# A change to a kernel

A Trainium2 kernel in raw Bass. Each change is traced through the code before it is run; then its result is given, and at the end why.

## The inputs

From the reference program:

~~~python
kernel_name = 'mk_gnn_preln_d1_gnn_r8_573406'
_drawn_inputs = setup_inputs
def setup_inputs(seed: int=0):
    np.random.seed(seed)
    _w = jnp.asarray
    def _rec_inputs():
        import jax
        import jax.numpy as jnp
        _gk = jax.random.key(seed)
        x = -0.000202 + 1 * jax.random.normal(jax.random.fold_in(_gk, 1), (6250, 128), jnp.float32)
        src = jax.random.randint(jax.random.fold_in(_gk, 2), (200000,), 0, 6250, jnp.int32)
        dst = jnp.minimum((6250 * jax.random.uniform(jax.random.fold_in(_gk, 3), (200000,)) ** 2.0).astype(jnp.int32), 49999)
        _o = jnp.argsort(dst, stable=True)
        src = src[_o]
        dst = dst[_o]
        edge_attr_128 = -5.16925e-05 + 1.00005 * jax.random.normal(jax.random.fold_in(_gk, 12), (200000, 128), jnp.float32)
        return (x, src, dst, edge_attr_128)
    x, src, dst, edge_attr_128 = _rec_inputs()
    def _L0_gnn_setup():
        import jax, jax.numpy as jnp
        import numpy as np
        C = 128
        N_NODES = 6250
        N_EDGES = 100000
        BN_EPS = 1e-05
        def batchnorm(h, w, b):
            mu = jnp.mean(h, axis=0)
            var = jnp.mean((h - mu) ** 2, axis=0)
            return (h - mu) * jax.lax.rsqrt(var + BN_EPS) * w + b
        key = jax.random.key(seed)
        ks = jax.random.split(key, 10)
        lim1 = 1.0 / np.sqrt(2 * C)
        lim2 = 1.0 / np.sqrt(2 * C)
        return {'x': jax.random.normal(ks[0], (N_NODES, C), dtype=jnp.float32), 'edge_index': jax.random.randint(ks[1], (2, N_EDGES), 0, N_NODES), 'edge_attr': jax.random.normal(ks[2], (N_EDGES, C), dtype=jnp.float32), 'u': jax.random.normal(ks[3], (256, C), dtype=jnp.float32), 'batch': jax.random.randint(ks[4], (N_NODES,), 0, 256), 'w1': jax.random.uniform(ks[5], (C, 2 * C), jnp.float32, -lim1, lim1), 'b1': jax.random.uniform(ks[6], (C,), jnp.float32, -lim1, lim1), 'bn1_w': jnp.ones((C,), jnp.float32), 'bn1_b': jnp.zeros((C,), jnp.float32), 'w2': jax.random.uniform(ks[7], (C, 2 * C), jnp.float32, -lim2, lim2), 'b2': jax.random.uniform(ks[8], (C,), jnp.float32, -lim2, lim2), 'bn2_w': jnp.ones((C,), jnp.float32), 'bn2_b': jnp.zeros((C,), jnp.float32)}
    _L0_gnn_all = _L0_gnn_setup()
    _L0_gnn_in = {k: v for k, v in _L0_gnn_all.items() if k in ('u', 'w1', 'b1', 'bn1_w', 'bn1_b', 'w2', 'b2', 'bn2_w', 'bn2_b')}
    del _L0_gnn_all
    return {'x': x, 'src': src, 'dst': dst, 'edge_attr_128': edge_attr_128, 'L0_gnn_u': _L0_gnn_in['u'], 'L0_gnn_w1': _L0_gnn_in['w1'], 'L0_gnn_b1': _L0_gnn_in['b1'], 'L0_gnn_bn1_w': _L0_gnn_in['bn1_w'], 'L0_gnn_bn1_b': _L0_gnn_in['bn1_b'], 'L0_gnn_w2': _L0_gnn_in['w2'], 'L0_gnn_b2': _L0_gnn_in['b2'], 'L0_gnn_bn2_w': _L0_gnn_in['bn2_w'], 'L0_gnn_bn2_b': _L0_gnn_in['bn2_b']}
def setup_inputs(seed=0):
    import zlib
    import numpy as np
    out = dict(_drawn_inputs(seed))
    spreads = {'L0_gnn_bn1_w': (1.0, 0.586),
     'L0_gnn_bn1_b': (0.0, 0.8),
     'L0_gnn_bn2_w': (1.0, 0.2),
     'L0_gnn_bn2_b': (0.0, 0.1)}
    factors = {'L0_gnn_b1': 8.0, 'L0_gnn_b2': 8.0}
    for name, (base, spread) in spreads.items():
        noise = np.random.default_rng([zlib.crc32(name.encode()), seed]).standard_normal(out[name].shape)
        drawn = base * np.exp(spread * noise) if base else spread * noise
        out[name] = jnp.asarray(drawn.astype(out[name].dtype))
    for name, factor in factors.items():
        out[name] = (out[name] * factor).astype(out[name].dtype)
    return out
~~~

## The kernel

This version passes the check below. Parts that the changes do not touch are left out, as marked.

~~~python
from contextlib import ExitStack
import concourse.bass as bass
from concourse import mybir
F32 = mybir.dt.float32
F32R = mybir.dt.float32r
BF16 = mybir.dt.bfloat16
I16 = mybir.dt.int16
I32 = mybir.dt.int32
U32 = mybir.dt.uint32
ALU = mybir.AluOpType
ACT = mybir.ActivationFunctionType
AX_X = mybir.AxisListType.X
ds = bass.ds
P = 128
K = 4
GE = P * K
U = 12
H = 3
CU = U // H
EB = 6
NPS = 3
PU = U // 2
WIN = 48
HALF = 64
BANK = 512
LN_EPS = 1e-5
# ... lines 27 to 34 stand in the diff
    if isinstance(value, int) and value <= 0:
        return
    eng.wait_ge(sem, value)
# ... lines 38 to 41 left out
def gnn_kernel(nc, x, src, dst, edge_attr, w1, b1, bn1_w, bn1_b, w2, b2, bn2_w, bn2_b, out):
    N, C = x.shape
    E = edge_attr.shape[0]
    assert C == P
    NT = -(-N // P)
    NP = NT * P
    N_LAST = N - (NT - 1) * P
    LTURNS = NT // LT
    assert LTURNS * LT == NT
    FULL = E // GE
# ... lines 52 to 54 left out
    LOOPED = TURNS * U
    TAIL_ROWS = (E - FULL * GE) // K
    assert 0 < TAIL_ROWS < P and FULL * GE + TAIL_ROWS * K == E
    GROUPS = FULL + 1
# ... lines 59 to 61 left out
    SPLIT_STEPS = 2 * LTURNS
    PICKED = range(SPLIT_STEPS + GAP, LOOPED, GAP)
    REGULAR = GROUPS - len(PICKED)
    assert FULL not in PICKED and PICKED[-1] < LOOPED
    X_TILES = 2
    X_TURNS = (NT - 1) // X_TILES
    assert X_TURNS * X_TILES == NT - 1 and 1 + X_TURNS < TURNS
    def picked_to(n):
# ... lines 70 to 75 stand in the diff
    ROW_CHUNKS = 8
    ROW_BATCH = P // (2 * ROW_CHUNKS)
    ROW_K = K - 1
    BY_ROWS = [next(n for n in range((f + 1) * ROW_CHUNKS * H + 8, GROUPS) if n not in PICKED)
               for f in range(FULL // H // ROW_CHUNKS - 1)]
    assert BY_ROWS[-1] < LOOPED
    def rows_of(n):
        return P if n < FULL else TAIL_ROWS
    CHUNKS = FULL // H
    SWIN = BANK
    NWIN = -(-N // SWIN)
    TABLE = max(NWIN * SWIN, N + WIN)
    PARTS = TURNS - 1
    COLS = -(-N // PARTS)
    assert PARTS <= P and PARTS * COLS <= TABLE and 2 * COLS <= GROUPS * K
# ... lines 91 to 94 left out
    assert TURNS3 * U3 == CHF and TURNS3 >= 3
    CH_TAIL = N - CHF * CH
    assert CH_TAIL <= P
    p_dram = nc.dram_tensor("p_table", [NP, C], F32, kind="Internal").ap()
# ... lines 99 to 104 stand in the diff
            return ctx.enter_context(nc.sbuf_tensor(name, shape, dt))
        def sb_over(name, base, shape, dt):
            return nc.alloc_sbuf_tensor_at(name, shape, dt, offset=base)
        def next_base():
            return -(-nc.sbuf_base // 32) * 32
        def sem(name):
            return ctx.enter_context(nc.semaphore(name))
        ps = ctx.enter_context(nc.psum_tensor("ps", [P, 8, BANK], F32))
        ident = sb("ident", [P, P])
        ones_bf = sb("ones_bf", [P, P], BF16)
# ... lines 115 to 120 left out
        src_all = w_all[:, :, :].rearrange("p a b -> p (a b)").bitcast(I32)
        wT = sb("wT", [P, 4, C])
        vecs = sb("vecs", [P, 6])
        x_base = next_base()
        x_sb = sb("x_sb", [P, NT, C])
        hT = sb("hT", [P, NP])
        agg_base = next_base()
        agg = sb("agg", [P, 2, TABLE])
        agg_flat = agg[:, :, :].rearrange("p a n -> p (a n)")
# ... lines 130 to 141 stand in the diff
        IB = BLK * GE
        assert 5 * IB <= 2 * TABLE
        raw = [agg_flat[:, i * IB:(i + 1) * IB] for i in range(5)]
# ... lines 145 to 147 left out
        dmin = sb("dmin", [P, BLK])
        dmax = sb("dmax", [P, BLK])
        dspan = sb("dspan", [P, BLK])
        dspan1 = sb("dspan1", [P, 1])
        span_all = sb("span_all", [1, 1])
        base_i = sb("base_i", [P, BLK], I32)
        edge_buf = sb("edge_buf", [P, 2 * EB + U + 4, GE])
        e_buf = edge_buf[:, 0:EB, :]
        z_buf = edge_buf[:, EB:2 * EB, :]
        g_buf = edge_buf[:, 2 * EB:2 * EB + U, :]
        t_buf = edge_buf[:, 2 * EB + U:, :]
        zi_buf = edge_buf[:, 0:U, :]
        f_buf = g_buf[:, 0:6, :]
        m_buf = g_buf[:, 6:12, :]
        hot_bf = sb("hot_bf", [P, NPS, K, WIN], BF16)
        hot_base = next_base()
# ... lines 164 to 172 stand in the diff
        bias_1 = sb("bias_1", [P, 2])
        minus_w = sb("minus_w", [P, 2])
        src_space = src_idx[:, :, :].rearrange("p g k -> p (g k)").bitcast(F32)
        cnt_part, inv_part = [src_space[0:PARTS, i * COLS:(i + 1) * COLS] for i in range(2)]
        bn_mv = sb("bn_mv", [P, 2])
        bn_k = sb("bn_k", [P, 5])
        stats2 = sb("stats2", [P, CHF + 1, 6])
        bn2_mv = sb("bn2_mv", [P, 2])
        bn2_k = sb("bn2_k", [P, 5])
# ... lines 182 to 224 left out
        g_in = [sem(f"g_in{s}") for s in range(U)]
        row_idx_in = [sem(f"row_idx_in{b}") for b in range(2)]
        rows_in = [sem(f"rows_in{b}") for b in range(2)]
        e_turned = sem("e_turned")
# ... lines 229 to 235 stand in the diff
        high_masked = sem("high_masked")
# ... lines 237 to 247 stand in the diff
        cnt_hot = sem("cnt_hot")
        cnt_ready = sem("cnt_ready")
        cnt_added = sem("cnt_added")
# ... lines 251 to 291 left out
        e_full = edge_attr[0:FULL * GE, :].rearrange("(g p k) c -> p g (k c)", p=P, k=K)
        e_tail = edge_attr[FULL * GE:E, :].rearrange("(p k) c -> p (k c)", k=K)
        out_full = out[0:CHF * CH, :].rearrange("(n t p) c -> p n t c", p=P, t=CH // P)
        def count(it, s):
            return it * U + s
# ... lines 297 to 306 stand in the diff
        turn_bank = [ps[:, U3 + b, :] for b in range(U3)]
        def edge_turns(eng, turn):
            turn(0, U)
            with eng.Fori(1, TURNS) as it:
                turn(it, U)
            turn(TURNS, SHORT)
        def scale_tiles(eng, it, tiles, scale):
            eng.wait_ge(ln_ready, it + 1)
            wait(eng, x_turned, it - 1)
# ... lines 316 to 318 left out
        def load_indices(eng, raw_idx, ids, landed):
            b0 = (BLK - 1) * P * GE
            eng.dma_start(raw_idx[:, 0:BLK - 1, :], ids[0:b0].rearrange("(j g e) -> g j e", g=P, e=GE)).then_inc(landed, 16)
            eng.dma_start(raw_idx[0:B_ROWS, BLK - 1, :], ids[b0:FULL * GE].rearrange("(g e) -> g e", e=GE)).then_inc(landed, 16)
            eng.dma_start(raw_idx[B_ROWS:B_ROWS + 1, BLK - 1, 0:TAIL_E],
                          ids[FULL * GE:E].rearrange("(g e) -> g e", g=1)).then_inc(landed, 16)
            eng.dma_start(raw_idx[B_ROWS:B_ROWS + 1, BLK - 1, TAIL_E:GE],
                          ids[FULL * GE:FULL * GE + GE - TAIL_E].rearrange("(g e) -> g e", g=1)).then_inc(landed, 16)
# ... lines 327 to 335 left out
        def _(sp):
# ... lines 337 to 350 left out
            for it in range(LTURNS):
                sp.wait_ge(p_kept, it + 1)
                sp.dma_start(p_view[:, it, :, :], x_sb[:, it * LT:(it + 1) * LT, :]).then_inc(p_out, 16)
            sp.wait_ge(x_turned, LTURNS)
            def load_edges(c):
                half = c % 2
# ... lines 357 to 363 stand in the diff
                z_complete(c * H + H)
                sp.dma_start(z_dram[c, :, :], z_buf[:, half * H:(half + 1) * H, :].rearrange("p a b -> p (a b)")).then_inc(z_out[half], 16)
            def load_bases():
# ... lines 367 to 370 left out
            def load_sources(j):
                n = PICKED[j]
                wait(sp, src_ready, j)
                sp.dma_start(src_all, src[n * GE:(n + 1) * GE].partition_broadcast(P)).then_inc(src_row_in, 16)
            row_src = src[0:FULL * GE].rearrange("(g p k) -> g k p", p=P, k=K)
            def load_row_indices(f):
                sp.dma_start(row_idx[:, f % 2, :], row_src[BY_ROWS[f]:BY_ROWS[f] + 1, ROW_K, :],
                             allow_slow_non_contiguous=True).then_inc(row_idx_in[f % 2], 16)
            def fetch_rows(c, half):
                f, part = divmod(c - 2, ROW_CHUNKS)
                if not 0 <= f < len(BY_ROWS):
                    return
                first = (part * 2 + half) * ROW_BATCH
                if first == 0:
# ... lines 385 to 391 stand in the diff
                for i, node in enumerate(nodes):
                    p = first + i
                    sp.dma_start(win_rows[p:p + 1, f % 2, :], p_dram[ds(node, 1), :]).then_inc(rows_in[f % 2], 16)
                if part == ROW_CHUNKS - 1 and half == 1 and f + 2 < len(BY_ROWS):
# ... lines 396 to 398 left out
            for c in range(CHUNKS):
                load_edges(c)
                fetch_rows(c, 0)
                if c == 1:
# ... lines 403 to 408 stand in the diff
                if c >= 2:
                    store_z(c - 2)
                fetch_rows(c, 1)
            sp.wait_ge(e_turned, FULL - H)
            sp.dma_start(e_buf[0:TAIL_ROWS, 0, :], e_tail).then_inc(e_in[0], 16)
            store_z(CHUNKS - 2)
            def store_rest():
                store_z(CHUNKS - 1)
                z_complete(GROUPS)
                sp.dma_start(z_dram[CHUNKS, :, 0:TAIL_E], z_buf[:, 0, 0:TAIL_E]).then_inc(z_out[0], 16)
# ... lines 419 to 421 left out
            def load_z(it, c):
                if isinstance(it, int) and it == 0 and c == 0:
                    sp.wait_ge(e_turned, GROUPS)
                    for landed in z_out:
                        sp.wait_ge(landed, 16 * U)
                if isinstance(it, int) and it == 0 and c == 2:
                    store_rest()
                    all_z_stored()
                    sp.wait_ge(z_counted, GROUPS)
                wait(sp, lin_ready, (it - 1) * PU + -(-(c * H + H) // 2))
                sp.dma_start(zi_buf[:, c * H:(c + 1) * H, :].rearrange("p a b -> p (a b)"),
                             z_dram[ds(it * CU + c, 1), :, :].rearrange("n p f -> (n p) f")).then_inc(z_in[c], 16)
            def invert_counts():
                sp.dma_start(cnt_dram.rearrange("(o n) -> o n", o=1), agg[0:1, 1, 0:PARTS * COLS]).then_inc(cnt_out, 16)
# ... lines 436 to 439 left out
            def take_inverse(n):
                sp.dma_start(agg[:, 1, ds(n * COLS, COLS)], inv_dram[ds(n * COLS, COLS)].partition_broadcast(P)).then_inc(inv_in, 16)
            def turn_c(it, groups):
# ... lines 443 to 447 left out
                if isinstance(it, int) and it == 0:
                    sp.wait_ge(cnt_added, GROUPS + 1)
# ... lines 450 to 456 left out
            with sp.If(wide < WIN):
                turn_c(0, U)
                sp.wait_ge(q_ready, PICKED[-1] + 1)
                with sp.Fori(1, 1 + X_TURNS) as it:
                    turn_c(it, U)
                    load_x_again((it - 1) * X_TILES, X_TILES)
                load_x_end()
                with sp.Fori(1 + X_TURNS, TURNS) as it:
                    turn_c(it, U)
                turn_c(TURNS, SHORT)
                sp.wait_ge(lin_ready, (TURNS - 1) * PU + -(-(SHORT + 1) // 2))
                sp.dma_start(zi_buf[:, SHORT, 0:TAIL_E], z_dram[CHUNKS, :, 0:TAIL_E]).then_inc(z_in[SHORT // H], 16)
            with sp.Else():
                sp.wait_ge(q_ready, PICKED[-1] + 1)
# ... lines 471 to 476 stand in the diff
                with sp.Fori(0, CHUNKS) as n:
                    for s in range(H):
                        sp.wait_ge(slow_elu, n * H + s + 1)
                        sp.dma_start(e_buf[:, 0, :], z_dram[ds(n, 1), :, s * GE:(s + 1) * GE].rearrange("n p f -> (n p) f")).then_inc(slow_in, 16)
                sp.wait_ge(slow_elu, FULL + 1)
                sp.dma_start(e_buf[:, 0, 0:TAIL_E], z_dram[CHUNKS, :, 0:TAIL_E]).then_inc(slow_in, 16)
                sp.wait_ge(slow_added, GROUPS * NWIN + 1)
# ... lines 484 to 487 left out
            def store_res(it, s):
                wait(sp, res_ready, it * U3 + s + 1)
                sp.dma_start(out_full[:, ds(it * U3 + s, 1), :, :].rearrange("p n t c -> p (n t) c"),
                             res_buf[:, s, :].rearrange("p (t c) -> p t c", c=C)).then_inc(res_out[s], 16)
# ... lines 492 to 495 left out
            sp.dma_start(out[CHF * CH:N, :], res_buf[0:CH_TAIL, 0, 0:C]).then_inc(res_out[0], 16)
# ... lines 497 to 500 left out
        def _(pool):
            pool.memset(src_raw[:, BLK - 1, :], 0).then_inc(idx_cleared, 1)
            pool.memset(dst_raw[:, BLK - 1, :], 0).then_inc(idx_cleared, 1)
            pool.memset(x_sb[:, NT - 1, :], 0.0).then_inc(x_cleared, 1)
            pool.memset(ident[:, :], 0.0).then_inc(ident_zero, 1)
# ... lines 506 to 516 left out
            for i in range(LTURNS):
                tiles = slice(i * LT, (i + 1) * LT)
                pool.wait_ge(ln_step, (i + 1) * LT)
                pool.tensor_tensor(rstd[:, tiles], ln_mv[:, tiles, 1], ln_eps[:, :], ALU.add).then_inc(ln_root, 1)
# ... lines 521 to 526 left out
            def gather(n):
                r = regular_to(n)
                rows = rows_of(n)
                for k in range(ROW_K if n in BY_ROWS else K):
# ... lines 531 to 534 left out
                    ).then_inc(g_in[r % U], 16)
            pool.wait_ge(idx_kept, 1)
            pool.wait_ge(p_out, 16 * LTURNS)
            for n in range(GROUPS):
                if n in PICKED:
                    continue
                r = regular_to(n)
# ... lines 542 to 548 stand in the diff
            pool.wait_ge(bn_step, 2)
            pool.tensor_tensor(bn_k[:, 0:1], bn_k[:, 0:1], minus_half[:, 0:1], ALU.pow).then_inc(bn_step, 1)
            def line(it, q, groups, cols):
                m = it * PU + q
                for c in sorted({2 * q // H, (2 * q + groups - 1) // H}):
                    pool.wait_ge(z_in[c], 16 * (it + 1))
                wait(pool, lin_turned, m - NPS + 1)
            def line_now(it, q, groups, cols):
                f = q % NPS * 2
                pool.tensor_scalar(f_buf[:, f:f + 2, :].rearrange("p a b -> p (a b)")[:, 0:cols],
                                   zi_buf[:, 2 * q:2 * q + 2, :].rearrange("p a b -> p (a b)")[:, 0:cols],
                                   bn_k[:, 1:2], bn_k[:, 4:5], ALU.mult, ALU.add).then_inc(lin_ready, 1)
            def turn_c(it, groups):
                for q in range(groups // 2):
                    after, slot = norm(it, q + 2, PU)
                    following = (after, slot, 2, 2 * GE)
# ... lines 565 to 567 left out
                    if not ends:
                        line(*following)
                        line_now(*following)
            pool.wait_ge(flag_ready, 1)
# ... lines 572 to 578 stand in the diff
                for it in range(TURNS):
                    turn_c(it, U)
                turn_c(TURNS, SHORT)
                pool.wait_ge(win_added, GROUPS)
            with pool.Else():
                pool.wait_ge(slow_added, GROUPS * NWIN + 1)
            pool.wait_ge(inv_in, 16 * PARTS)
            def ratio(it, s, cols):
                n = it * U3 + s
                cs = ds(n * CH, cols)
                wait(pool, mean_ready, n - U3 + 1)
                pool.tensor_tensor(ratio_buf[:, s, 0:cols], agg[:, 0, cs], agg[:, 1, cs], ALU.mult).then_inc(ratio_ready, 1)
            node_chunks(pool, ratio)
            pool.wait_ge(bn_step, 7)
            pool.tensor_scalar(bn2_k[:, 0:1], bn2_mv[:, 1:2], BN_EPS, None, ALU.add).then_inc(bn_step, 1)
# ... lines 594 to 596 left out
        def _(pe):
            pe.wait_ge(consts_ready, 7)
            pe.wait_ge(w_in, 32)
            for i, w in enumerate((w1_sb, w2_sb)):
                for j in range(2):
                    last = pe.transpose(ps[:, 6, (2 * i + j) * C:(2 * i + j + 1) * C], w[:, j * C:(j + 1) * C], ident[:, :])
            last.then_inc(w_turned, 1)
            def turn_indices(what, ready, value, first):
                pe.wait_ge(ready, value)
                for n in range(first, first + BLK):
                    if n >= 2:
                        pe.wait_ge(idx_kept, n - 1)
                    for k in range(K):
                        last = pe.transpose(ps[:, 7 - n % 2, k * P:(k + 1) * P], what[:, n - first, k:GE:K], ident[:, :])
                    last.then_inc(idx_turned, 1)
            pe.wait_ge(wT_ready, 2)
            def turn_x(it):
# ... lines 614 to 616 left out
                for t in range(LT):
                    last = pe.transpose(tr_bank[it % 2][:, t * P:(t + 1) * P], x_st[it % 2][:, t * P:(t + 1) * P], ident[:, :])
                last.then_inc(x_turned, 1)
            def table(it):
                pe.wait_ge(hT_kept, it + 1)
                wait(pe, p_kept, it - 1)
                for t in range(LT):
                    tile = it * LT + t
                    last = pe.matmul(p_bank[it % 2][:, t * P:(t + 1) * P], hT[:, tile * P:(tile + 1) * P], wT[:, 0, :], start=True, stop=True)
                last.then_inc(p_product, 1)
# ... lines 627 to 631 left out
            pe.wait_ge(p_kept, LTURNS - 1)
# ... lines 633 to 637 left out
            pe.transpose(ps[0:1, 6, 0:P], dspan1[:, 0:1], ident[:, :]).then_inc(span_turned, 1)
            pe.wait_ge(p_kept, LTURNS)
            pe.wait_ge(flag_ready, 1)
            def turn_edges(n):
                rows = rows_of(n)
                if n % H == 0:
                    pe.wait_ge(e_in[n // H % 2], 16 * (n // EB + 1))
                wait(pe, eT_ready, n - EDGE_BANKS + 1)
                for k in range(K):
                    last = pe.transpose(edge_bank[n % EDGE_BANKS][:, k * rows:(k + 1) * rows],
                                        e_buf[0:rows, n % EB, k * C:(k + 1) * C], ident[0:rows, 0:rows])
                last.then_inc(e_turned, 1)
            def product(n):
                edges = K * rows_of(n)
                pe.wait_ge(eT_ready, n + 1)
# ... lines 653 to 666 stand in the diff
                for k in range(K):
# ... lines 668 to 675 stand in the diff
                pe.wait_ge(node_hot_ready, order + 1)
                if order == 0:
                    pe.wait_ge(low_ready, LTURNS)
                    pe.wait_ge(high_ready, LTURNS)
                pe.matmul(pick_bank, p_high[:, a, :], node_hot[order % RING], start=(a == 0), stop=False)
                last = pe.matmul(pick_bank, p_low[:, a, :], node_hot[order % RING], start=False, stop=False)
                last.then_inc(node_hot_used, 1)
            def window_counts(n):
                rows = rows_of(n)
                pe.wait_ge(cnt_hot, n + 1)
                wait(pe, cnt_added, n + 1)
                for k in range(K):
                    last = pe.matmul(cnt_bank, ones_bf[0:rows, :], hot_bf[0:rows, n % NPS, k, :],
                                     start=(k == 0), stop=(k == K - 1))
                last.then_inc(cnt_ready, 1)
            turn_edges(0)
            for n in range(GROUPS):
                if n + 1 < GROUPS:
                    turn_edges(n + 1)
                for block_now in blocks_of(n):
                    pick_rows(*block_now)
# ... lines 697 to 704 stand in the diff
            def turn_lines(it, q, groups, rows):
                m = it * PU + q
                f = q % NPS * 2
                pe.wait_ge(lin_ready, m + 1)
                wait(pe, elu_ready, m - 2 + 1)
                for g in range(groups):
                    for k in range(K):
                        last = pe.transpose(pair_bank[q % 2][0:rows, g, k * C:(k + 1) * C],
                                            f_buf[:, f + g, k * rows:(k + 1) * rows], ident[:, :])
                last.then_inc(lin_turned, 1)
            def windows(it, q, groups, rows):
# ... lines 716 to 718 left out
                wait(pe, rows_copied, m)
                for k in range(K):
                    for g in range(groups):
                        last = pe.matmul(ps[g * HALF:(g + 1) * HALF, 4, 0:C], one_hot[0:rows, q % NPS, g, k, :],
                                         m_buf[0:rows, q % NPS * 2 + g, k * C:(k + 1) * C],
                                         start=(k == 0), stop=(k == K - 1), tile_position=(0, g * HALF))
                last.then_inc(win_ready, 1)
            def turn_windows(it, q, groups):
# ... lines 727 to 729 left out
                wait(pe, win_added, 2 * (m - 1))
                pe.transpose(ps[:, 6 + q % 2, 0:used], win_rows[0:used, q % 2, :], ident[0:used, 0:used]).then_inc(win_turned, 1)
            def turn_c(it, groups):
                for q in range(groups // 2):
                    turn_lines(it, q, 2, P)
                    before, slot = norm(it, q - 2, PU)
                    if exists(before):
                        windows(before, slot, 2, P)
                    before, slot = norm(it, q - 3, PU)
# ... lines 739 to 752 left out
            with pe.Else():
                def slow_group(n, rows):
                    pe.wait_ge(slow_elu, n + 2)
                    for k in range(K):
                        last = pe.transpose(edge_bank[0][0:rows, k * C:(k + 1) * C],
                                            z_buf[:, 0, k * rows:(k + 1) * rows], ident[:, :])
                    last.then_inc(slow_turned, 1)
                    with pe.Fori(0, NWIN) as w:
# ... lines 761 to 768 left out
                        for k in range(K):
                            last = pe.matmul(win_bank[1][:, :], ones_bf[0:rows, :], hot[:, k, :].bitcast(BF16)[:, 1:2 * SWIN:2],
# ... lines 771 to 782 left out
            def turn_nodes(it, s, cols):
# ... lines 784 to 786 left out
                for t in range(-(-cols // P)):
                    rows = min(P, cols - t * P)
                    last = pe.transpose(turn_bank[s][0:rows, t * C:(t + 1) * C], node_buf[:, s, t * P:t * P + rows], ident[:, :])
# ... lines 790 to 793 left out
        def _(act):
            act.dma_start(w1_sb, w1).then_inc(w_in, 16)
            act.dma_start(w2_sb, w2).then_inc(w_in, 16)
            def keep_indices(kept, first):
                for n in range(first, first + BLK):
# ... lines 799 to 801 left out
                    act.activation(kept[:, j * P:j * P + size, :].rearrange("p g k -> p k g"),
                                   ps[:, 7 - n % 2, :].rearrange("p (k g) -> p k g", k=K)[:, :, 0:size], ACT.Copy).then_inc(idx_kept, 1)
# ... lines 804 to 808 left out
            def keep_table(it):
                act.wait_ge(p_product, it + 1)
                act.activation(x_sb[:, it * LT:(it + 1) * LT, :].rearrange("p t c -> p (t c)"), p_bank[it % 2], ACT.Copy).then_inc(p_kept, 1)
# ... lines 812 to 821 left out
            keep_indices(abs_dst, 2 * BLK)
            def keep_eT(n):
                edges = K * rows_of(n)
                act.wait_ge(e_turned, n + 1)
                wait(act, q_ready, n - NPS + 1)
                act.activation(t_buf[:, n % NPS, 0:edges], edge_bank[n % EDGE_BANKS][:, 0:edges], ACT.Copy).then_inc(eT_ready, 1)
            def keep_z(n):
                edges = K * rows_of(n)
                act.wait_ge(q_ready, n + 1)
# ... lines 831 to 843 stand in the diff
                act.activation(p_high[:, i * LT:(i + 1) * LT, :].rearrange("p t c -> p (t c)"), high_now[:, :], ACT.Copy).then_inc(high_ready, 1)
            act.wait_ge(vec_in, 16 * 6)
            keep_eT(0)
            for n in range(GROUPS):
                if n + 1 < GROUPS:
                    keep_eT(n + 1)
                keep_z(n)
# ... lines 851 to 857 stand in the diff
                act.wait_ge(lin_turned, m + 1)
                wait(act, win_ready, m - NPS + 1)
                f = q % NPS * 2
                b = q % 2 * 2
                act.activation(m_buf[0:rows, f:f + groups, :], ps[0:rows, b:b + groups, :], ACT.Exp,
                               bias=minus_one[0:rows, 0:1]).then_inc(exp_ready, 1)
            def copy_rows(it, q, groups):
# ... lines 865 to 867 left out
                wait(act, win_turned, m - 2 + 1)
                act.activation(win_rows[0:used, q % 2, :], ps[0:used, 4, 0:C], ACT.Copy).then_inc(rows_copied, 1)
            def turn_c(it, groups):
                for q in range(groups // 2):
                    exponent(it, q, 2, P)
                    before, slot = norm(it, q - 2, PU)
# ... lines 874 to 911 left out
        def _(dve):
# ... lines 913 to 950 left out
            dve.tensor_reduce(span_all[:, :], ps[0:1, 6, 0:P], AX_X, ALU.max).then_inc(span_step, 1)
# ... lines 952 to 954 left out
            dve.memset(agg[:, 1, :], 0.0).then_inc(cnt_added, 1)
            dve.wait_ge(base_in, 16)
            def statistics(n):
# ... lines 958 to 981 stand in the diff
                dve.tensor_scalar(high_now[:, :].bitcast(I32), chunk.bitcast(I32), HIGH_BITS, None, ALU.bitwise_and).then_inc(high_masked, 1)
                dve.wait_ge(high_masked, i + 1)
                dve.tensor_tensor(p_low[:, i * LT:(i + 1) * LT, :].rearrange("p t c -> p (t c)"), chunk, high_now[:, :],
                                  ALU.subtract).then_inc(low_ready, 1)
            def clear_one_hot():
                dve.wait_ge(node_hot_used, len(PICKED) * NT)
                dve.memset(one_hot[:, :, :, :, :].rearrange("p n g k w -> p (n g k w)"), 0.0).then_inc(hot_cleared, 1)
            def clear_sums(part):
                size = TABLE // 4
                dve.wait_ge(node_hot_used, len(PICKED) * NT)
                dve.memset(agg[:, 0, part * size:(part + 1) * size], 0.0).then_inc(sums_cleared, 1)
            def gather_looped():
                dve.wait_ge(z_counted, LOOPED)
                dve.memset(late_stats[:, 0:1], float(LOOPED * GE)).then_inc(late_step, 1)
                dve.bn_aggr(late_stats[:, 1:3], stats[:, :, :].rearrange("p n f -> p (n f)")).then_inc(late_step, 1)
                dve.wait_ge(late_step, 2)
                dve.tensor_scalar(late_stats[:, 2:3], late_stats[:, 2:3], float(LOOPED * GE), None, ALU.mult).then_inc(late_step, 1)
# ... lines 999 to 1004 left out
            def count_hot(n):
                rows = rows_of(n)
                wait(dve, cnt_ready, n - NPS + 1)
                hot(hot_bf[0:rows, n % NPS, :, :], n, 1, rows, iota[:, 0:WIN]).then_inc(cnt_hot, 1)
            def add_counts(n):
# ... lines 1010 to 1012 left out
                table = agg[:, 1, ds(base, WIN)]
                dve.tensor_tensor(table, table, cnt_bank, ALU.add).then_inc(cnt_added, 1)
            count_hot(0)
            for n in range(GROUPS + 1):
                if n > 0:
# ... lines 1018 to 1025 stand in the diff
                    statistics(n - 1)
                if n < SPLIT_STEPS and n % 2 == 0:
                    split_low(n // 2)
# ... lines 1029 to 1034 left out
            def bn_scale(mv, k, weight, minus_weight, shift, first):
# ... lines 1036 to 1039 left out
                dve.scalar_tensor_tensor(out=k[:, 4:5], in0=mv[:, 0:1], scalar=k[:, 2:3], in1=shift,
                                         op0=ALU.mult, op1=ALU.add).then_inc(bn_step, 1)
            dve.tensor_scalar(bias_1[:, 0:1], vecs[:, 1:2], 1.0, None, ALU.add).then_inc(late_step, 1)
            dve.tensor_scalar(bias_1[:, 1:2], vecs[:, 4:5], 1.0, None, ALU.add).then_inc(late_step, 1)
# ... lines 1044 to 1046 left out
            dve.wait_ge(z_counted, GROUPS)
# ... lines 1048 to 1051 left out
            def elu(it, q, groups, rows):
# ... lines 1053 to 1055 left out
                edges = m_buf[0:rows, f:f + groups, :]
# ... lines 1057 to 1078 left out
            LAG_C = 3
            def turn_c(it, groups):
                for q in range(groups // 2):
# ... lines 1082 to 1084 left out
                    before, slot = norm(it, q - LAG_C, PU)
# ... lines 1086 to 1096 left out
            with dve.If(wide < WIN):
# ... lines 1098 to 1102 left out
                for q in range(SHORT // 2 - LAG_C, SHORT // 2):
                    for g in range(2):
                        add_window(*norm(TURNS, q, PU), g)
# ... lines 1106 to 1111 stand in the diff
                dve.memset(agg[:, 1, :], 0.0).then_inc(slow_added, 1)
                dve.wait_ge(slow_added, 1)
                def slow_group(n, rows):
                    line = z_buf[:, 0, 0:K * rows]
# ... lines 1116 to 1118 left out
                    dve.tensor_scalar(line, e_buf[:, 0, 0:K * rows], bn_k[:, 1:2], bn_k[:, 4:5], ALU.mult, ALU.add).then_inc(slow_lin, 1)
# ... lines 1120 to 1123 left out
                    dve.tensor_copy(now, abs_dst[:, ds(n, 1), :].rearrange("p n k -> p (n k)")).then_inc(slow_dst, 1)
                    with dve.Fori(0, NWIN) as w:
# ... lines 1126 to 1128 left out
                        for k in range(K):
                            last = dve.tensor_scalar(z_buf[:, 2 + k, :], iota[:, :], now[:, k:k + 1], None, ALU.is_equal)
                        last.then_inc(slow_hot, 1)
# ... lines 1132 to 1135 left out
                        dve.tensor_tensor(table, table, ps[:, 6:8, :], ALU.add).then_inc(slow_added, 1)
# ... lines 1137 to 1151 left out
            def node_elu(it, s, cols):
                n = it * U3 + s
                line = node_buf[:, s, 0:cols]
# ... lines 1155 to 1167 left out
            LAG = 2
            for first, second in ((mean, node_statistics), (node_elu, residual)):
                if second is residual:
                    dve.wait_ge(x_again, 16 * (X_TURNS + 1))
                def turn_nodes(it, chunks, cols):
                    for s in range(chunks):
                        first(it, s, cols)
                        before, slot = norm(it, s - LAG, U3)
# ... lines 1176 to 1209 left out
~~~

## The check

Each version is built for the chip and then run in the instruction-level simulator with its race detector on. The run must end, and the outputs must be finite and agree with the reference within bounds. A version can fail by a data race, a semaphore race, a deadlock, NaN or inf, wrong values, a read of memory that it has not written, or a refusal by the build. The simulator fills memory that was never written with NaN and refuses most reads of bytes that still belong to an earlier tile.

## Change 1, to the kernel above

~~~diff
--- before.py
+++ after.py
@@ -27,8 +27,8 @@
 BN_EPS = 1e-5
 LT = 7
 ACT_TILES = 3
-GAP = 10
-RING = 5
+GAP = 11
+RING = 8
 HIGH_BITS = -4096
 EDGE_BANKS = 2
 def wait(eng, sem, value):
@@ -70,6 +70,7 @@
         return sum(1 for g in PICKED if g < n)
     def regular_to(n):
         return n - picked_to(n)
+    REGULAR_GROUPS = [n for n in range(GROUPS) if n not in PICKED]
     def blocks_of(step):
         return [(j * NT + a, j, a) for j, g in enumerate(PICKED) for a in range(NT)
                 if g - (GAP - 1) + a * (GAP - 1) // NT == step]
@@ -99,6 +100,7 @@
     z_dram = nc.dram_tensor("z_edges", [CHUNKS + 1, P, H * GE], F32, kind="Internal").ap()
     cnt_dram = nc.dram_tensor("counts", [PARTS * COLS], F32, kind="Internal").ap()
     inv_dram = nc.dram_tensor("inverse_counts", [PARTS * COLS], F32, kind="Internal").ap()
+    abs_dram = nc.dram_tensor("abs_dst_dram", [P, GROUPS * K], F32, kind="Internal").ap()
     base_dram = nc.dram_tensor("base_row_dram", [BLK * P], I32, kind="Internal").ap()
     with ExitStack() as ctx:
         def sb(name, shape, dt=F32):
@@ -130,12 +132,13 @@
         LC = LT * P
         p_high = sb_over("p_high", x_base, [P, NT, C], F32R)
         p_low = sb_over("p_low", agg_base, [P, NT, C], F32R)
-        src_16 = agg[:, 0, NT * C:NT * C + GE // 2].bitcast(I16)
-        assert NT * C + GE // 2 <= TABLE
         node_id = sb("node_id", [P, NT])
         src_idx = sb("src_idx", [P, GROUPS, K], I32)
         rel_dst = sb("rel_dst", [P, GROUPS, K])
+        abs_base = next_base()
         abs_dst = sb("abs_dst", [P, GROUPS, K])
+        node_hot_c = sb_over("node_hot_c", abs_base, [P, 3, GE], F32R)
+        assert 3 * GE <= GROUPS * K
         base_row = sb("base_row", [1, BLK * P], I32)
         flag = sb("flag", [1, 1], I32)
         row_idx = sb("row_idx", [1, 2, P], I32)
@@ -164,9 +167,9 @@
         one_hot = sb("one_hot", [P, NPS, 2, K, HALF])
         node_hot_a = sb_over("node_hot_a", hot_base, [P, 3, GE], F32R)
         rest_base = next_base()
-        node_hot_b = sb("node_hot_b", [P, RING - 3, GE], F32R)
+        node_hot_b = sb("node_hot_b", [P, RING - 6, GE], F32R)
         high_now = sb_over("high_now", rest_base, [P, LC], F32)
-        node_hot = [node_hot_a[:, i, :] for i in range(3)] + [node_hot_b[:, i, :] for i in range(RING - 3)]
+        node_hot = [node_hot_a[:, i, :] for i in range(3)] + [node_hot_b[:, i, :] for i in range(RING - 6)] + [node_hot_c[:, i, :] for i in range(3)]
         win_rows = sb("win_rows", [P, 2, C])
         stats = sb("stats", [P, LOOPED, 6])
         late_stats = sb("late_stats", [P, 3 + 6 * (GROUPS - LOOPED)])
@@ -229,7 +232,6 @@
         eT_ready = sem("eT_ready")
         q_ready = sem("q_ready")
         q_saved = sem("q_saved")
-        g_turned = sem("g_turned")
         picked_saved = sem("picked_saved")
         src_row_in = sem("src_row_in")
         high_ready = sem("high_ready")
@@ -237,11 +239,12 @@
         low_ready = sem("low_ready")
         src_ready = sem("src_ready")
         node_hot_ready = sem("node_hot_ready")
+        abs_out = sem("abs_out")
+        abs_in = sem("abs_in")
         node_hot_used = sem("node_hot_used")
         sums_cleared = sem("sums_cleared")
         x_again = sem("x_again")
         z_counted = sem("z_counted")
-        z_saved = sem("z_saved")
         bn_step = sem("bn_step")
         late_step = sem("late_step")
         bn1_ready = sem("bn1_ready")
@@ -297,10 +300,10 @@
         tr_bank = [ps[:, b:b + 2, :].rearrange("p a b -> p (a b)")[:, 0:LT * P] for b in (0, 4)]
         p_bank = [ps[:, b:b + 2, :].rearrange("p a b -> p (a b)")[:, 0:LT * P] for b in (2, 6)]
         edge_bank = [ps[:, b, :] for b in range(EDGE_BANKS)]
-        z_bank = ps[:, 2, :]
+        z_bank = [ps[:, 2 + 2 * b, :] for b in range(2)]
         pick_bank = ps[:, 3, :]
-        g_bank = [ps[:, 4 + b, :] for b in range(2)]
         cnt_bank = ps[:, 6, 0:WIN]
+        src_bank = [ps[:, 5 + 2 * b, :] for b in range(2)]
         win_bank = [ps[:, 6 + b, :] for b in range(2)]
         iota_row = ps[:, 5, 0:WIN]
         y_bank = [ps[:, b, :] for b in range(U3)]
@@ -357,7 +360,7 @@
                 wait(sp, e_turned, c * H - EB + H)
                 sp.dma_start(e_buf[:, half * H:(half + 1) * H, :], e_full[:, c * H:(c + 1) * H, :]).then_inc(e_in[half], 16)
             def z_complete(n):
-                wait(sp, z_saved, regular_to(n))
+                wait(sp, q_saved, regular_to(n))
                 wait(sp, picked_saved, picked_to(n))
             def store_z(c):
                 half = c % 2
@@ -385,7 +388,7 @@
                     sp.wait_ge(p_out, 16 * LTURNS)
                     sp.wait_ge(row_idx_in[f % 2], 16 * (f // 2 + 1))
                     if f >= 2:
-                        sp.wait_ge(g_turned, regular_to(BY_ROWS[f - 2]) + 1)
+                        sp.wait_ge(q_ready, BY_ROWS[f - 2] + 1)
                 _, nodes = nc.values_load_multi_w_load_instructions(
                     row_idx[0:1, f % 2, first:first + ROW_BATCH], engines=(mybir.EngineType.SP,), min_val=0, max_val=N - 1,
                     skip_runtime_bounds_check_because="node numbers are below N")
@@ -403,6 +406,7 @@
                     load_bases()
                     sp.wait_ge(idx_kept, 3 * BLK)
                     load_sources(0)
+                    sp.dma_start(abs_dram, abs_dst[:, :, :].rearrange("p g k -> p (g k)")).then_inc(abs_out, 16)
                 for j in range(1, len(PICKED)):
                     if (PICKED[j] - GAP) // H - 1 == c:
                         load_sources(j)
@@ -471,6 +475,7 @@
                 with sp.Fori(0, X_TURNS) as n:
                     load_x_again(n * X_TILES, X_TILES)
                 load_x_end()
+                sp.dma_start(abs_dst[:, :, :].rearrange("p g k -> p (g k)"), abs_dram).then_inc(abs_in, 16)
                 store_rest()
                 all_z_stored()
                 sp.wait_ge(z_counted, GROUPS)
@@ -542,7 +547,9 @@
                 if n == H:
                     pool.wait_ge(idx_kept, BLK)
                 if r % H == 0:
-                    wait(pool, g_turned, min(r - U + H, REGULAR - U))
+                    before = min(r - U + H, REGULAR - U)
+                    if before > 0:
+                        pool.wait_ge(q_ready, REGULAR_GROUPS[before - 1] + 1)
                 gather(n)
             pool.wait_ge(bn_step, 1)
             pool.tensor_scalar(bn_k[:, 0:1], bn_mv[:, 1:2], BN_EPS, None, ALU.add).then_inc(bn_step, 1)
@@ -572,7 +579,7 @@
             wide = pool.value_load(flag[0:1, 0:1], min_val=0, max_val=N)
             with pool.If(wide < WIN):
                 pool.wait_ge(bn1_ready, 1)
-                pool.wait_ge(g_turned, REGULAR)
+                pool.wait_ge(q_ready, GROUPS)
                 for q in range(2):
                     line(0, q, 2, 2 * GE)
                     line_now(0, q, 2, 2 * GE)
@@ -653,14 +660,14 @@
                 if n in PICKED:
                     pe.matmul(pick_bank[:, 0:edges], wT[:, 1, :], t_buf[:, n % NPS, 0:edges], start=False, stop=True).then_inc(q_ready, 1)
                 else:
-                    wait(pe, q_saved, regular_to(n))
-                    pe.matmul(z_bank[:, 0:edges], wT[:, 1, :], t_buf[:, n % NPS, 0:edges], start=True, stop=True).then_inc(q_ready, 1)
-            def turn_gathered(n):
+                    r = regular_to(n)
+                    wait(pe, q_saved, r - 1)
+                    pe.matmul(z_bank[r % 2][:, 0:edges], wT[:, 1, :], t_buf[:, n % NPS, 0:edges], start=True, stop=False)
+            def add_gathered(n):
                 r = regular_to(n)
                 rows = rows_of(n)
                 missing = sum(1 for g in BY_ROWS if g <= n and regular_to(g) % U == r % U)
                 pe.wait_ge(g_in[r % U], 16 * (K * (r // U + 1) - missing))
-                wait(pe, z_saved, r - 1)
                 if n in BY_ROWS:
                     f = BY_ROWS.index(n)
                     pe.wait_ge(rows_in[f % 2], 16 * P * (f // 2 + 1))
@@ -668,8 +675,9 @@
                     gathered = g_buf[0:rows, r % U, k * C:(k + 1) * C]
                     if n in BY_ROWS and k == ROW_K:
                         gathered = win_rows[0:rows, f % 2, :]
-                    last = pe.transpose(g_bank[r % 2][:, k * rows:(k + 1) * rows], gathered, ident[0:rows, 0:rows])
-                last.then_inc(g_turned, 1)
+                    last = pe.matmul(z_bank[r % 2][:, k * rows:(k + 1) * rows], gathered, ident[0:rows, 0:rows],
+                                     start=False, stop=(k == K - 1), is_transpose=True)
+                last.then_inc(q_ready, 1)
             def pick_rows(order, j, a):
                 if a == 0:
                     wait(pe, picked_saved, j)
@@ -697,8 +705,8 @@
                 window_counts(n)
                 product(n)
                 if n not in PICKED:
-                    turn_gathered(n)
-            pe.wait_ge(z_saved, REGULAR)
+                    add_gathered(n)
+            pe.wait_ge(q_saved, REGULAR)
             pe.wait_ge(picked_saved, len(PICKED))
             pe.wait_ge(cnt_added, GROUPS + 1)
             pair_bank = [ps[:, 2 * b:2 * b + 2, :] for b in range(2)]
@@ -831,13 +839,12 @@
                 if n % H == 0:
                     wait(act, z_out[n // H % 2], 16 * (n // EB))
                 wait(act, z_counted, n - EB + 1)
-                bank, saved = (pick_bank, picked_saved) if n in PICKED else (z_bank, q_saved)
+                bank, saved = (pick_bank, picked_saved) if n in PICKED else (z_bank[regular_to(n) % 2], q_saved)
                 act.activation(z_buf[:, n % EB, 0:edges], bank[:, 0:edges], ACT.Identity, bias=vecs[:, 5:6]).then_inc(saved, 1)
             def spread_sources(j):
                 act.wait_ge(src_row_in, 16 * (j + 1))
-                wait(act, node_hot_ready, j * NT)
-                act.activation(src_16.rearrange("p (k g) -> p k g", k=K),
-                               src_all.rearrange("p (g k) -> p k g", k=K), ACT.Copy).then_inc(src_ready, 1)
+                wait(act, node_hot_ready, (j - 1) * NT)
+                act.activation(src_bank[j % 2].rearrange("p (k g) -> p k g", k=K), src_all.rearrange("p (g k) -> p k g", k=K), ACT.Copy).then_inc(src_ready, 1)
             def split_high(i):
                 act.wait_ge(low_ready, i + 1)
                 act.wait_ge(p_out, 16 * LTURNS)
@@ -851,7 +858,7 @@
                 if n < SPLIT_STEPS and n % 2 == 1:
                     split_high(n // 2)
                 for j, g in enumerate(PICKED):
-                    if n == g - GAP - 1:
+                    if n == g - GAP - 3:
                         spread_sources(j)
             def exponent(it, q, groups, rows):
                 m = it * PU + q
@@ -958,24 +965,20 @@
                 if n in PICKED:
                     dve.wait_ge(picked_saved, picked_to(n) + 1)
                 else:
-                    dve.wait_ge(z_saved, regular_to(n) + 1)
+                    dve.wait_ge(q_saved, regular_to(n) + 1)
                 if n >= LOOPED:
                     own = late_stats[:, 3 + 6 * (n - LOOPED):9 + 6 * (n - LOOPED)]
                 else:
                     own = stats[:, n, :]
                 dve.bn_stats(own, z_buf[:, n % EB, 0:K * rows_of(n)]).then_inc(z_counted, 1)
-            def add_gathered(n):
-                r = regular_to(n)
-                edges = K * rows_of(n)
-                line = z_buf[:, n % EB, 0:edges]
-                dve.wait_ge(g_turned, r + 1)
-                dve.wait_ge(q_saved, r + 1)
-                dve.tensor_tensor(line, line, g_bank[r % 2][:, 0:edges], ALU.add).then_inc(z_saved, 1)
             def match_nodes(order, j, a):
                 if a == 0:
                     dve.wait_ge(src_ready, j + 1)
+                if order == 0:
+                    dve.wait_ge(abs_out, 16)
+                    dve.wait_ge(high_ready, LTURNS)
                 wait(dve, node_hot_used, order - RING + 1)
-                dve.tensor_scalar(node_hot[order % RING], src_16, node_id[:, a:a + 1], None, ALU.is_equal).then_inc(node_hot_ready, 1)
+                dve.tensor_scalar(node_hot[order % RING], src_bank[j % 2], node_id[:, a:a + 1], None, ALU.is_equal).then_inc(node_hot_ready, 1)
             def split_low(i):
                 chunk = x_sb[:, i * LT:(i + 1) * LT, :].rearrange("p t c -> p (t c)")
                 wait(dve, high_ready, i)
@@ -1018,8 +1021,6 @@
                     add_counts(n - 1)
                 if n + 1 < GROUPS:
                     count_hot(n + 1)
-                if n > 0 and n - 1 not in PICKED:
-                    add_gathered(n - 1)
                 for block_next in blocks_of(n + 1):
                     match_nodes(*block_next)
                 if n > 0:
@@ -1106,6 +1107,7 @@
                 add_window(TURNS, SHORT // 2, 0)
             with dve.Else():
                 dve.tensor_scalar(bn_k[:, 3:4], bn_k[:, 4:5], 1.0, None, ALU.subtract).then_inc(slow_bias, 1)
+                dve.wait_ge(abs_in, 16)
                 for ahead in (slow_elu, slow_turned, slow_win):
                     dve.engine_nop().then_inc(ahead, 1)
                 dve.wait_ge(cnt_added, GROUPS + 1)
~~~

### Trace

1. The diff, in order.
   - `GAP` 10→11 and `RING` 5→8.
   - `REGULAR_GROUPS` is a Python list of the groups not in `PICKED`.
   - `abs_dram` is a new DRAM tensor.
   - `src_16` is dropped. `node_hot_c` lies over `abs_dst`. `node_hot_b` is sized `RING - 6`.
   - Semaphores `g_turned` and `z_saved` go. `abs_out` and `abs_in` come.
   - PSUM: `z_bank` is banks 2 and 4, `src_bank` is banks 5 and 7, and `g_bank` goes.
   - SP: `z_complete` uses `q_saved`, the row fetch waits on `q_ready`, `abs_dst` is saved, and it is restored in the Else branch.
   - Pool: the gather wait and the wait before `line` move to `q_ready`.
   - PE: `product` leaves its group open, and `add_gathered` adds transposes into `z_bank`.
   - ACT: `keep_z` chooses its bank, and `spread_sources` writes PSUM and runs two steps earlier.
   - DVE: the gathered add goes, and `match_nodes` reads PSUM with new waits. The Else branch waits on `abs_in`.

2. Constants. N=6250 gives NT=49 and LTURNS=7. E=200000 gives FULL=390, GROUPS=391, TAIL_ROWS=80. SPLIT_STEPS=14, so PICKED starts at 25 and continues 36, 47. With LOOPED taken as 384 it ends at 377, which is 33 picked and 358 regular groups. `FULL not in PICKED` holds: 390-25=365 is not a multiple of 11.

3. Space. `node_hot_b` has 2 slots before and after. `node_hot_c` needs 3*512=1536 elements and `abs_dst` has 391*4=1564, so the assert holds. No SBUF growth is printed.

4. Does `node_hot_c` destroy `abs_dst` too early? SP issues the save after `sp.wait_ge(idx_kept, 3 * BLK)`, which covers `keep_indices(abs_dst, 2 * BLK)`. DVE waits `abs_out` 16 before order 0, and 16 is the full count of that single DMA. The printed later reader of `abs_dst` is `slow_group`. SP refills the buffer after `q_ready` reaches `PICKED[-1] + 1`, when every pick has been issued and completed on PE, and DVE waits `abs_in`. The body of `hot` is left out. The printed `rel_dst` fits the window compare, so nothing printed contradicts the overlay.

5. Does `node_hot_b` collide with `high_now`? Order 0 waits `high_ready` 7. ACT reaches `split_high(6)` at n=13, needing `low_ready` 7, which DVE gives at n=12. DVE matches order 0 at n=14 (block step 25-10=15, taken as n+1). ACT at n=13 also needs `z_counted` 8, already given by DVE. There is no cycle, and the overlay is ordered.

6. `src_bank` for j=0, 1, 2 uses banks 5, 7, 5. `spread_sources(2)` runs at n=47-14=33 and waits `node_hot_ready` 49, which is all reads of j=0. j=1 waits for 0, having its own bank. The last, j=32, waits 31*49, the end of j=30. So ACT writes one bank while DVE may read only the other. Counts uses bank 6, z uses 2 and 4, picked uses 3, edges use 0 and 1. No two live users share a bank.

7. The setup user of bank 5 is `tr_bank[1]`, and those of bank 7 are `p_bank[1]` and the index turns. ACT first writes bank 5 at n=11, after `keep_z(11)` waited for `z_counted` 7, so the DVE setup work is behind it. ACT itself evacuated the tables, and PE waits for `p_kept` LTURNS before the edge turns whose `e_turned` ACT waits for. Bank 7 is first written at n=22. These reuses are ordered.

8. Source row. `src_all` is int32. ACT converts it to fp32 in PSUM, a 4-byte write as the Trainium skill's PSUM page asks. Node numbers below 6250 are exact. Layouts `(k g)` and `(g k)` match the former ones. DVE has one PSUM tensor input with a pointer scalar, which is legal.
   `load_sources(1)` comes at c=(36-11)//3-1=7 and waits `src_ready` 1, given at ACT step 11. ACT needs the row at n=22. SP before it needs `e_turned` 18 and earlier z stores. For a general g, the chunk load needs at most about g-17 turns while ACT needs the row at g-14, so the loop moves.

9. `q_ready` order. A picked group increments once in `product` and a regular one once in `add_gathered`. PE runs groups in order, so value n+1 means group n is finished. `keep_eT`, `keep_z` and the Else waits keep their meaning.

10. `z_bank` reuse. Regular r uses bank 2+2*(r%2) and waits `q_saved` r-1. r=2 waits for 1, the evacuation of r=0. r=357 waits for 356, the evacuation of r=355. Correct depth of two. `keep_z` uses `regular_to(n) % 2`, the same parity. ACT saves regular groups in order, so `z_complete` and `statistics` may count `q_saved`.

11. Does the transpose add or overwrite? `product` uses `start=True`, setting the bits of columns 0:edges. Four fp32 transposes follow with `start=False`, k covering 128 columns (80 in the tail, 320 in all), exactly the product's columns. Could they overwrite? The Trainium skill's PSUM page says it is a transpose of 1- or 2-byte elements that never accumulates. `g_buf`, `win_rows`, `ident` and PSUM are fp32 here. With the bit set, a TensorE write without `first_mm` adds. The page also has TensorE writes landing in issue order, so product precedes transposes without a wait.
   Shape: out [128, rows], stationary [rows, 128], moving [rows, rows], consistent with `in.T @ identity`. Only k=3 carries `stop`. The same page says `last_mm` behaves as 0x0. The sum equals the former DVE add, and the bias is added once in `keep_z`. How the builder treats an accumulating transpose is the residual uncertainty.

12. Gather slots. At r=12, before=3, waiting for REGULAR_GROUPS[2]+1=3, so slots 0..2 are free. At r=357, before=min(348, 346)=346, index 345=357-12, which is exactly the needed slot. `win_rows` waits for `BY_ROWS[f - 2] + 1`, the last reader of that half. `line` over `f_buf` waits for 391, after all gathers are consumed.

13. Ring of eight. Match order waits `node_hot_used` order-7. DVE prepares at most 5 blocks for step n+1, so it needs at most blocks of PE step n, whose `pick_rows` precede `window_counts(n)` and depend on nothing DVE has yet to issue. The first block of the next picked group falls at PE step g+1, just after `product(g)`, with `picked_saved` obtainable from ACT step g. Nothing circular appears.

14. Removed waits. PE ends with `q_saved` REGULAR and `picked_saved`, so banks 0-4 are free for `pair_bank` and windows. Bank 7's match reads precede PE's picks through `node_hot_ready`. Uses of the removed names in unseen lines cannot be judged.

15. Weighed: every new count and overlay closes. The riskiest new access is the fp32 transpose adding into `z_bank`, closed by `start=False` on columns whose bits `product` has just set. The forecast is a pass, with some doubt over that instruction's treatment.

Verdict before the run: it passes the check (chance of passing: 77 in 100).

### Result

The version passed the check. It also gave the right result on a Trainium2 chip.

## Why change 1 passed

A near version read memory that it had not written, or went out of bounds:

~~~text
RuntimeError: Attempt to read data for sbuf tensor high_now_53 (id: 39) accessed memory that's potentially conflicting with
  - node_hot_b (line 107, 
~~~

From that version to this one:

~~~diff
--- before.py
+++ after.py
@@ -977,4 +977,5 @@
                 if order == 0:
                     dve.wait_ge(abs_out, 16)
+                    dve.wait_ge(high_ready, LTURNS)
                 wait(dve, node_hot_used, order - RING + 1)
                 dve.tensor_scalar(node_hot[order % RING], src_bank[j % 2], node_id[:, a:a + 1], None, ALU.is_equal).then_inc(node_hot_ready, 1)
~~~

The tightest place is the overlay of `node_hot_b` on `high_now`: `high_now = sb_over("high_now", rest_base, [P, LC], F32)` shares its bytes. ACT reads `high_now` seven times in `split_high`, the last at its step 13. PICKED starts at 25, so DVE issues orders 0 to 4 at n=14, and orders 3 and 4 write `node_hot_b`. With `RING = 8`, the `node_hot_used` wait is not positive for them.

Before the change, the first picked group was 24 and `spread_sources(0)` ran at n == 24-10-1 = 13, after `split_high(6)` on ACT's in-order queue. The wait on `src_ready` 1 therefore covered the last read. Now 25-11-3 = 11, so `src_ready` comes before `split_high(6)`. The earlier `statistics(12)` only reaches `keep_z(12)`, also before that read.

The added `dve.wait_ge(high_ready, LTURNS)` at order 0 restores the order, because all seven reads increment `high_ready` on completion. The near version differs only by this line. Its message names a read of `high_now_53` conflicting with `node_hot_b`; the pair is likely ACT's `split_high(6)` and DVE's order 3 write. The rule comes from the code's overlay and the message: overlaid bytes must not be rewritten before their last read completes.

The trace in hindsight. The forecast was right. Step 5 decided it: order 0 waits `high_ready` 7 before `node_hot_b` is written. It did not note that the earlier `spread_sources` had removed the old protection.

Step 7 is false in "waited for `z_counted` 7": `keep_z(11)` waits 11-6+1 = 6.

Step 15 called the fp32 transpose into `z_bank` the riskiest access. The simulator pass and the correct chip result settle that it adds in this use. Step 4 rested on the left-out body of `hot`, steps 7 and 14 on unseen setup and uses, and step 2 took LOOPED as 384 with the definition of `TURNS` left out. The wide Else branch is not run as far as the result shows.

To carry over. When a change moves a producer earlier or deepens a ring whose slots overlay another buffer, check whether the semaphore the first slot writer waits on still follows the overlaid buffer's last read, and find the wait that replaces it if not.
